# A change to a kernel

A Trainium2 kernel in raw Bass. Each change is traced through the code before it is run; then its result is given, and at the end why.

## The kernel

This version passes the check below. Parts that the changes do not touch are left out, as marked.

~~~python
from contextlib import ExitStack
import concourse.bass as bass
from concourse import mybir
F32 = mybir.dt.float32
F32R = mybir.dt.float32r
U32 = mybir.dt.uint32
ROW = 516
RSTD_AT, SHIFT_AT, MIX_AT = 512, 513, 514
I32 = mybir.dt.int32
ALU = mybir.AluOpType
ACT = mybir.ActivationFunctionType
AX = mybir.AxisListType
ds = bass.ds
P = 128
CH = 512
EPS = 1e-5
HEADS, DH = 16, 32
HG = P // DH
WIDEST = 30.0
# ... lines 20 to 31 stand in the diff
AHEAD_TILES = 2
SHIFT_PART = 2
TERMS = ((0, 0), (0, 1), (1, 0))
PIECE_ENDS = (1, 4, 7, 10, 13, 16, 19, 22)
def build_program(nc, x, ctxT, Wq, bq, Wk, bk, Wv, bv, Wo, bo, WeT, be, WrT, br, out):
    L, D = x.shape
    S = ctxT.shape[1]
    KT = D // P
    NG = HEADS // HG
    NC = L // CH
    NSC = -(-S // CH)
    NT = -(-S // P)
    SP_ = NT * P
    LAST = S - (NT - 1) * P
    NE = br.shape[0]
    SCALE = float(DH) ** -0.5
    TPC = CH // P
    def dram(name, shape, dt):
        return nc.dram_tensor(name, shape, dt, kind="Internal").ap()
    kh_d = dram("kh_scratch", [P, NG, SP_], F32)
    kl_d = dram("kl_scratch", [P, NG, SP_], F32)
    v_d = dram("v_scratch", [P, NT, D], F32)
    qh_d = dram("qh_scratch", [P, NG, L], F32)
    ql_d = dram("ql_scratch", [P, NG, L], F32)
    shift_d = dram("shift_scratch", [HG, NG, L], F32)
    o_d = dram("o_scratch", [HEADS, P, KT, 2 * P], F32)
    table = dram("token_rows", [L, 2 * ROW], F32)
    ctx = ExitStack()
    with ctx:
        def sb(name, shape, dt, where=None):
            return (where or ctx).enter_context(nc.sbuf_tensor(name, shape, dt))
        def sem(name):
            return ctx.enter_context(nc.semaphore(name))
        psum = ctx.enter_context(nc.psum_tensor("psum", [P, 8, CH], F32))
# ... lines 66 to 81 left out
        wo_lo_ready = sem("wo_lo_ready")
# ... lines 83 to 85 left out
        last = last_results(sb, sem, dram, shared_rows, o_d, o_stored)
# ... lines 87 to 94 left out
def projections(nc, mem, sb0, sem, psum, ident, ident_ready, unbounded, g):
    L, D, S, KT, NG, NC, NSC, NT, LAST, TPC = (g[n] for n in "L D S KT NG NC NSC NT LAST TPC".split())
    x, ctxT, kh_d, kl_d, v_d, qh_d, ql_d, SCALE = (g[n] for n in "x ctxT kh_d kl_d v_d qh_d ql_d SCALE".split())
    last_w = S - (NSC - 1) * CH
    with mem:
        def sb(name, shape, dt):
            return sb0(name, shape, dt, mem)
# ... lines 102 to 188 left out
        with nc.Block() as block:
            @block.sync
            def _(sp):
# ... lines 192 to 208 left out
                def store_kv(c, b, w):
# ... lines 210 to 216 left out
                    else:
# ... lines 218 to 220 left out
                        sp.dma_start(v_d[0:LAST, ds(c * TPC + full, 1), :], v_sb[b][0:LAST, full:full + 1, :]).then_inc(v_stored[b], 16)
# ... lines 222 to 258 left out
            def _(pool):
# ... lines 260 to 273 left out
                pool.tensor_tensor(w_lo[2][:], w_raw[2][:], w_hi[2][:].bitcast(F32), ALU.subtract).then_inc(wq_lo_ready, 1)
# ... lines 275 to 285 left out
            def _(act):
                for k in range(KT):
                    last = k == KT - 1
                    act.wait_ge(first_in[k], 32)
                    act.activation(w_hi[0][:, k, :], w_raw[0][:, k, :], ACT.Copy).then_inc(w_hi_ready if last else first_hi, 1)
                    act.activation(a_hi[0][:, k, :], raw[0][:, k, :], ACT.Copy).then_inc(c_hi if last else first_hi, 1)
                def ctx_chunk(c, b, i, w):
                    act.wait_ge(c_in[b], 16 * (i + b))
                    act.wait_ge(v_mm, (c - 1) * TPC)
                    act.activation(a_hi[b][:, :, 0:w], raw[b][:, :, 0:w], ACT.Copy).then_inc(c_hi, 1)
# ... lines 296 to 302 left out
                act.activation(w_hi[1][:], w_raw[1][:], ACT.Copy).then_inc(w_hi_ready, 1)
                act.wait_ge(w_in[2], 16)
                act.activation(w_hi[2][:], w_raw[2][:], ACT.Copy).then_inc(w_hi_ready, 1)
# ... lines 306 to 319 left out
                def x_split(c, b):
                    for k in range(KT):
                        act.wait_ge(x_turned, c * KT + (k + 1))
                        act.activation(a_hi[b][:, k, :], psum[:, k, :], ACT.Copy).then_inc(x_hi, 1)
# ... lines 324 to 345 left out
            def _(dve):
                def w_low(n):
                    dve.wait_ge(w_hi_ready, n + 1)
                    dve.tensor_tensor(w_lo[n][:], w_raw[n][:], w_hi[n][:].bitcast(F32), ALU.subtract).then_inc(w_lo_ready, 1)
                def ctx_low(c, b, w):
                    dve.wait_ge(c_hi, c + 1)
                    dve.tensor_tensor(a_lo[b][:, :, 0:w], raw[b][:, :, 0:w], a_hi[b][:, :, 0:w].bitcast(F32),
                                      ALU.subtract).then_inc(c_lo, 1)
                def k_low(c, b, w):
                    for j in range(NG):
                        dve.wait_ge(k_hi, c * NG + (j + 1))
                        dve.scalar_tensor_tensor(out=o_lo[b][:, j, 0:w], in0=psum[:, j, 0:w], scalar=bk_col[:, j:j + 1],
                                                 in1=o_hi[b][:, j, 0:w].bitcast(F32), op0=ALU.add, op1=ALU.subtract).then_inc(k_lo, 1)
                def v_chunk(c, b, i, w):
                    dve.wait_ge(v_stored[b], i * 16)
                    for t in range(-(-w // P)):
                        n = min(P, w - t * P)
                        dve.wait_ge(v_mm, c * TPC + (t + 1))
                        dve.tensor_tensor(v_sb[b][0:n, t, :], psum[0:n, 4 + t, :], bv_all[0:n, :], ALU.add).then_inc(v_out, 1)
                        if t == min(1, w // P - 1):
                            search(k_norms, c, K_SUM_BANK, w, k_summed, k_searched)
                def search(norms_of, c, bank, w, summed, searched):
                    dve.wait_ge(summed, c + 1)
                    dve.tensor_reduce(norms_of[:, ds(c, 1)], psum[:, bank, 0:w], AX.X, ALU.max).then_inc(searched, 1)
                for k in range(KT):
                    last = k == KT - 1
                    for wanted, now, ready in ((2 * k + 1, w_hi_ready, w_lo_ready), (2 * k + 2, c_hi, c_lo)):
                        dve.wait_ge(now if last else first_hi, 1 if last else wanted)
                        raw_k, hi_k, lo_k = (w_raw[0], w_hi[0], w_lo[0]) if ready is w_lo_ready else (raw[0], a_hi[0], a_lo[0])
                        dve.tensor_tensor(lo_k[:, k, :], raw_k[:, k, :], hi_k[:, k, :].bitcast(F32), ALU.subtract).then_inc(ready if last else first_lo, 1)
# ... lines 376 to 392 left out
                def ln(c, b, i):
# ... lines 394 to 408 left out
                    dve.tensor_scalar(var[:], mv[:, :, 1], EPS, None, ALU.add).then_inc(var_ready, 1)
# ... lines 410 to 420 left out
                def x_low(c, b):
                    for k in range(KT):
                        dve.wait_ge(x_hi, c * KT + (k + 1))
                        dve.tensor_tensor(a_lo[b][:, k, :], psum[:, k, :], a_hi[b][:, k, :].bitcast(F32),
                                          ALU.subtract).then_inc(x_lo, 1)
                def q_low(c, b, js):
                    for j in js:
                        dve.wait_ge(q_hi, c * NG + (j + 1))
                        dve.scalar_tensor_tensor(out=o_lo[b][:, j, :], in0=psum[:, 4 + j, :], scalar=bq_col[:, j:j + 1],
                                                 in1=o_hi[b][:, j, :].bitcast(F32), op0=ALU.add, op1=ALU.subtract).then_inc(q_lo, 1)
# ... lines 431 to 450 left out
                dve.tensor_reduce(k_norm[:], k_norms[:], AX.X, ALU.max).then_inc(fold, 1)
                dve.tensor_reduce(q_norm[:], q_norms[:], AX.X, ALU.max).then_inc(fold, 1)
# ... lines 453 to 455 left out
                dve.tensor_reduce(widest[:], psum[0:1, K_SUM_BANK, 0:P], AX.X, ALU.max).then_inc(fold, 1)
# ... lines 457 to 459 left out
                dve.tensor_scalar(too_wide[:], too_wide[:], -1.0, 1.0, ALU.mult, ALU.add).then_inc(fold, 1)
# ... lines 461 to 464 left out
            def _(pe):
                def products(bank, m, n, lhs, rhs):
                    terms = [(k, a, b) for k in range(KT) for a, b in ((0, 0), (0, 1), (1, 0))]
                    for q, (k, a, b) in enumerate(terms):
                        mm = pe.matmul(psum[0:m, bank, 0:n], lhs[a](k), rhs[b](k), start=q == 0, stop=q == len(terms) - 1)
                    return mm
                def sum_squares(c, bank, w, squared, summed):
                    pe.wait_ge(squared, (c + 1) * NG)
                    for j in range(NG):
                        mm = pe.matmul(psum[:, bank, 0:w], of_head[:, j, :], squares[:, j, 0:w], start=j == 0, stop=j == NG - 1)
# ... lines 475 to 491 left out
                for k in range(KT):
                    last = k == KT - 1
                    if not last:
# ... lines 495 to 499 left out
                    for j in range(NG):
                        terms = ((w_hi, a_hi), (w_hi, a_lo), (w_lo, a_hi))
                        for n, (W, A) in enumerate(terms):
                            mm = pe.matmul(psum[:, j, :], W[0][:, k, j * P:(j + 1) * P], A[0][:, k, :],
                                           start=k == 0 and n == 0, stop=last and n == len(terms) - 1)
                        if last:
# ... lines 506 to 547 left out
                        turn(c + 1, 1 - b)
                    q_products(c, b, range(half, NG))
                q_chunks(pe, q_chunk)
                pe.wait_ge(q_searched, NC - 1)
                sum_squares(NC - 1, Q_SUM_BANK, CH, q_squared, q_summed)
                pe.wait_ge(fold, 3)
# ... lines 554 to 565 stand in the diff
    o_left = sem("o_left")
    o_final = sem("o_final")
    return locals()
def load_queries(sp, g, b, it, count):
    for part, src in enumerate((g["qh_d"], g["ql_d"])):
        sp.dma_start(g["q_st"][b][:, part, :].bitcast(F32), src.rearrange("p j l -> p (j l)")[:, ds(it * CH, CH)]).then_inc(count, 16)
# ... lines 572 to 581 left out
def split_attended_high(act, g, i):
# ... lines 583 to 585 left out
    act.activation(attended_parts(g["q_st"], i)[0], attended(g["q_st"], i // 2)[:, :, i % 2, :].bitcast(F32), ACT.Copy).then_inc(g["attended_high"], 1)
def split_attended_low(dve, g, i):
    hi, lo = attended_parts(g["q_st"], i)
    dve.wait_ge(g["attended_high"], i + 1)
    dve.tensor_tensor(lo, attended(g["q_st"], i // 2)[:, :, i % 2, :].bitcast(F32), hi.bitcast(F32), ALU.subtract).then_inc(g["attended_low"], 1)
def project_rows(pe, psum, g, i, bank):
# ... lines 592 to 596 left out
    pe.matmul(psum[:, bank, :], picks, bo, start=True, stop=False)
    for t, (j, A, W) in enumerate(terms):
        mm = pe.matmul(psum[:, bank, :], A[:, j, :], W[:, j, :], start=False, stop=t == len(terms) - 1)
    mm.then_inc(g["wo_mm"], 1)
def store_result(eng, a, j, c):
    place = a["o_d"].rearrange("n (a d) k r -> n d a k r", d=DH)
    b, k = c % 2, c // 2
# ... lines 604 to 623 stand in the diff
    o = a["o_sb"][it % 2]
    dve.tensor_tensor(o, o, a["recip"], ALU.mult).then_inc(a["o_final"], 1)
def attention(nc, mem, sb0, sem, psum, unbounded, g):
    S, SP_, NG, NC, NT, LAST, SCALE, D, L = (g[n] for n in "S SP_ NG NC NT LAST SCALE D L".split())
    kh_d, kl_d, v_d, qh_d, ql_d, shift_d = (g[n] for n in "kh_d kl_d v_d qh_d ql_d shift_d".split())
    NIT = NG * NC
    NT = NT - 1
    REST = HG * LAST
    REST_ROWS = 2 * DH + REST
    STEPS = NT + 1
# ... lines 634 to 645 stand in the diff
        v_st = sb("v_st", [P, NT, P], F32)
        ones = sb("ones", [P, DH], F32)
        bo_raw = sb("bo_raw", [P, D], F32)
        rest_k_raw = sb("rest_k_raw", [P, NG, 2, LAST], F32)
        rest_k = sb("rest_k", [P, NG, 2, 3 * DH], F32R)
# ... lines 651 to 653 left out
        rest_ones = sb("rest_ones", [REST_ROWS, P], F32R)
        rest_mask = sb("rest_mask", [REST_ROWS, P], F32)
        rest_probs = sb("rest_probs", [REST_ROWS, CH], F32)
        rest_split = sb("rest_split", [REST_ROWS, CH], F32R)
        probs = sb("probs", [P, P_RING, HG, CH], F32)
        even_sums = [sb(f"even_sums{b}", [P, HG, CH], F32) for b in range(2)]
        odd_sums = sb("odd_sums", [P, HG, CH], F32)
        pile = sb("pile", [P, HG, CH], F32)
        wo_raw = even_sums[1]
        recip, o_sb = (results[n] for n in "recip o_sb".split())
# ... lines 664 to 666 left out
        cuts = [0, *PIECE_ENDS, NT]
        pieces = [(a, b - a) for a, b in zip(cuts, cuts[1:])]
        K_PIECES = len(pieces)
        piece_of = {a: n for n, (a, _) in enumerate(pieces)}
        filled = sem("filled")
        picks_filled = sem("picks_filled")
# ... lines 673 to 679 stand in the diff
        ma_q_in = sem("ma_q_in")
        ma_mm = sem("ma_mm")
        ma_max = sem("ma_max")
        ma_neg = sem("ma_neg")
        ma_fold = sem("ma_fold")
# ... lines 685 to 688 left out
        first_k_in = sem("first_k_in")
        first_v_in = sem("first_v_in")
        s_ready = sem("s_ready")
        first_done = sem("first_done")
        piled = sem("piled")
# ... lines 694 to 700 stand in the diff
        bo_high_ready, rest_in = g["bo_high_ready"], g["rest_in"]
# ... lines 702 to 714 stand in the diff
        def p_slot(it, t):
            return (it * NT + t) % P_RING
        def add_of(t):
            i = summed.index(t)
            return max(i - 2, i % 2)
# ... lines 720 to 726 left out
        with nc.Block() as block:
            @block.gpsimd
            def _(pool):
# ... lines 730 to 734 left out
                def pile_up(it, i):
                    t = PILED[i]
                    pool.wait_ge(exp_done, it * STEPS + place(t) + 1)
                    if i == 0:
                        if it > 0:
                            pool.wait_ge(added, it * adds)
                        pool.dma_start(out=pile[:], in_=probs[:, p_slot(it, t)]).then_inc(piled, 16)
# ... lines 742 to 760 stand in the diff
                    load_queries(sp, g, b, it, q_in[b])
                    if shifted:
                        load_shift(sp, g, b, it, q_in[b])
                def keys(j, before, n):
                    a, m = pieces[n]
                    if before is not None:
                        sp.wait_ge(s_ready, before * STEPS + place(a + m - 1) + 1)
                    sp.wait_ge(k_in[n % 2], 32 * (arrivals(j, n) - 1))
                    load_k(sp, j, a * P, piece_end(n) - a * P, k_in[n % 2])
                def values(j, before, n):
                    a, m = pieces[n]
                    if before is not None:
                        sp.wait_ge(pv_done, before * NT + (a + m))
                    sp.wait_ge(v_in[n % 2], 16 * (arrivals(j, n) - 1))
                    sp.dma_start(v_st[:, a:a + m, :], v_d[:, a:a + m, ds(j * P, P)]).then_inc(v_in[n % 2], 16)
                def result(it):
                    j, c = divmod(it, NC)
                    sp.wait_ge(o_final, it + 1)
                    store_result(sp, results, j, c)
                def fill_table(i):
                    rows = slice(i * L // FILL_ITS, (i + 1) * L // FILL_ITS)
                    sp.dma_start(g["table"][rows, ROW:ROW + D], g["x"][rows, :]).then_inc(g["table_filled"], 16)
                    sp.dma_start(g["table"][rows, ROW + D:2 * ROW], g["x"][rows, 0:ROW - D]).then_inc(g["table_filled"], 16)
                def step(it, shifted):
# ... lines 785 to 796 left out
                    if it + 2 < NIT:
                        sp.wait_ge(s_ready, (it + 1) * STEPS)
# ... lines 799 to 801 left out
                def weighted(shifted):
                    if shifted:
                        load_k(sp, 0, 0, piece_end(0), first_k_in)
                    for n in range(1, K_PIECES):
# ... lines 806 to 809 left out
                        if n == REST_AFTER:
                            sp.wait_ge(filled, FILLS)
                            for o in (0, DH, 2 * DH):
                                for h in range(HG):
                                    sp.dma_start(rest_raw[o + h * LAST:o + (h + 1) * LAST, :, h * DH:(h + 1) * DH],
                                                 v_d[0:LAST, NT, :].rearrange("p (j x) -> p j x", j=NG)[:, :, h * DH:(h + 1) * DH]).then_inc(rest_in, 16)
# ... lines 816 to 821 left out
                    sp.wait_ge(s_ready, (NIT - 1) * STEPS)
# ... lines 823 to 825 left out
                for part, src in enumerate((kh_d, kl_d)):
                    sp.dma_start(rest_k_raw[:, :, part, :], src[:, :, S - LAST:S]).then_inc(rest_k_in, 16)
# ... lines 828 to 848 left out
                sp.wait_ge(s_ready, NIT * STEPS)
# ... lines 850 to 852 left out
            @block.scalar
            def _(act):
                act.preload_act_table(ACT.Exp)
                def fetch(it):
                    act.wait_ge(pv_done, (it + 1) * NT)
# ... lines 858 to 883 stand in the diff
                            act.wait_ge(wo_in, 16)
                            act.activation(wo_hi, wo_raw[:], ACT.Copy).then_inc(wo_hi_ready, 1)
                        if it == 0 and t == REST_V_TILE:
                            act.wait_ge(rest_in, 16 * 3 * HG)
                            act.wait_ge(rest_v_stage, 3)
                            act.activation(rest_v[:], rest_raw[:], ACT.Copy).then_inc(rest_v_stage, 1)
                        if it == 1 and t == BO_TILE:
                            act.wait_ge(small_in, 48)
                            act.activation(bo_pair[:, 0:D], bo_raw[:], ACT.Copy).then_inc(bo_high_ready, 1)
                        act.wait_ge(s_ready, it * STEPS + place(t) + 1)
                        if it * NT + t >= P_RING:
                            was, u = divmod(it * NT + t - P_RING, NT)
                            act.wait_ge(pv_done, was * NT + u + 1)
                            if u in PILED:
                                act.wait_ge(piled, 16 * (was * len(PILED) + PILED.index(u) + 1))
                            else:
# ... lines 900 to 907 stand in the diff
                split_attended_high(act, g, 1)
                fetch(NIT - 1)
            @block.vector
            def _(dve):
                dve.memset(rest_raw[:], 0.0).then_inc(filled, 1)
# ... lines 913 to 920 left out
                for h in range(HG):
                    dve.memset(rest_shift[h * DH:h * DH + 1, :].rearrange("p (o x) -> p o x", x=DH)[:, :, h * LAST:(h + 1) * LAST].bitcast(F32), 1.0).then_inc(filled, 1)
                dve.wait_ge(filled, FILLS)
                for o in (0, DH):
                    dve.tensor_tensor(rest_mask[o:o + REST, :].rearrange("p (h d) -> p h d", d=DH),
                                      ident[o:o + REST, o:o + REST:2].unsqueeze(2).to_broadcast([REST, HG, DH]),
                                      ident[o:o + REST, o + 1:o + REST:2].unsqueeze(2).to_broadcast([REST, HG, DH]), ALU.add).then_inc(rest_v_stage, 1)
                dve.wait_ge(rest_v_stage, 2)
                dve.tensor_copy(rest_ones[:], rest_mask[:]).then_inc(rest_v_stage, 1)
                with dve.If(dve.value_load(unbounded[0:1, 0:1], min_val=0, max_val=1) == 1):
                    with dve.Fori(0, NIT) as it:
                        k = 0
                        for t in range(TPC):
                            for h in range(HG):
                                for half in range(2):
# ... lines 936 to 938 left out
                                    dve.tensor_reduce(mx[:, t, h, half:half + 1],
                                                      psum[:, 4 * half:8, :].rearrange("p b n -> p (b n)")[:, 0:w], AX.X, ALU.max).then_inc(ma_max, 1)
# ... lines 941 to 946 left out
                def rest_places(h):
                    return rest_k[h * DH:(h + 1) * DH].rearrange("p j a (o x) -> p (j a) o x", x=DH)[:, :, :, h * LAST:(h + 1) * LAST]
                def build_rest_keys():
                    dve.wait_ge(rest_k_in, 32)
                    for h in range(HG):
                        dve.tensor_copy(rest_places(h), rest_k_raw[h * DH:(h + 1) * DH].rearrange("p j a x -> p (j a) x").unsqueeze(2)
                                        .to_broadcast([DH, NG * 2, 3, LAST])).then_inc(rest_k_built, 1)
                def add(it, k):
                    t = summed[k + 2]
# ... lines 956 to 962 stand in the diff
                        dve.wait_ge(added, it * adds + k - 1)
                    a = probs[:, p_slot(it, summed[k])] if k < 2 else into[:]
                    nc.vector.tensor_tensor(into[:], a, probs[:, p_slot(it, t)], ALU.add).then_inc(added, 1)
                def merge(it):
                    total = even_sums[it % 2]
                    dve.wait_ge(added, it * adds + tile_adds)
                    nc.vector.tensor_tensor(total[:], total[:], odd_sums[:], ALU.add).then_inc(added, 1)
                    dve.wait_ge(added, it * adds + tile_adds + 1)
                    dve.wait_ge(piled, 16 * (it + 1) * len(PILED))
# ... lines 972 to 981 stand in the diff
                        add(it, k)
                        if it > 0:
                            if k == INVERT_AT:
                                invert_sums(dve, results, it - 1)
                            if k == NORMALISE_AT:
                                normalise(dve, results, it - 1)
# ... lines 988 to 991 left out
                for it in range(NIT):
                    if it == 1:
                        dve.wait_ge(wo_lo_ready, 1)
# ... lines 995 to 997 left out
            def _(pe):
                def products(it, t, h, term, start, stop):
                    part, of = TERMS[term]
                    rows = slice(h * DH, (h + 1) * DH)
                    return nc.tensor.matmul(psum[:, bank(t, h), :], k_st[rows, part, t * P:(t + 1) * P], q_st[it % 2][rows, of, :], start=start, stop=stop)
                def scores(it, t, shifted):
# ... lines 1004 to 1009 left out
                    if t == REST_TILE:
                        pe.wait_ge(exp_done, it * STEPS + REST_TILE)
                    elif it * NT + t >= 1:
                        pe.wait_ge(first_done, it * NT + t)
                    for term in range(len(TERMS)):
                        last = term == len(TERMS) - 1 and not shifted
                        for h in range(HG):
                            mm = products(it, t, h, term, term == 0, last)
                    if shifted:
                        for h in range(HG):
                            row = slice(h * DH, h * DH + 1)
                            mm = nc.tensor.matmul(psum[:, bank(t, h), :], shift_ones[row, :], q_st[it % 2][row, SHIFT_PART, :], start=False, stop=True)
                    mm.then_inc(s_ready, 1)
                def rest_scores(it, shifted):
                    b, j = it % 2, it // NC
                    pe.wait_ge(exp_done, it * STEPS + REST_TILE - 1)
                    if it == 0:
                        pe.wait_ge(rest_k_built, HG)
                    for term, (part, of) in enumerate(TERMS):
                        mm = nc.tensor.matmul(psum[0:REST_ROWS, REST_BANK, :], rest_k[:, j, part, 0:REST_ROWS], q_st[b][:, of, :],
                                              start=term == 0, stop=term == len(TERMS) - 1 and not shifted)
                    if shifted:
                        mm = nc.tensor.matmul(psum[0:REST_ROWS, REST_BANK, :], rest_shift[:, 0:REST_ROWS], q_st[b][:, SHIFT_PART, :], start=False, stop=True)
                    mm.then_inc(s_ready, 1)
                def weigh_rest(it):
                    pe.wait_ge(rest_ready, it + 1)
                    if it == 0:
                        pe.wait_ge(rest_v_stage, 5)
                    nc.tensor.matmul(psum[:, O_BANK, :], rest_v[:, it // NC, :], rest_split[:], start=False, stop=False)
                def over_keys(bank, lhs, rhs, start, stop):
                    for h in range(HG):
                        mm = nc.tensor.matmul(psum[h * DH:(h + 1) * DH, bank, :], lhs(h), rhs(h), start=start, stop=stop)
                    return mm
                def weigh(it, t):
# ... lines 1044 to 1046 left out
                        n = piece_of[t]
                        pe.wait_ge(v_in[n % 2], 16 * arrivals(it // NC, n))
                    pe.wait_ge(exp_done, it * STEPS + place(t) + 1)
                    if t == 0:
                        pe.wait_ge(o_left, it)
                    p = p_slot(it, t)
# ... lines 1053 to 1059 stand in the diff
                    if t >= NT:
                        it, t = it + 1, t - NT
# ... lines 1062 to 1069 stand in the diff
                        if it == 0 and t == 0:
                            for u in range(AHEAD_TILES):
                                ahead(0, u, shifted)
                        ahead(it, t + AHEAD_TILES, shifted)
                        if t == REST_AT:
# ... lines 1075 to 1077 left out
                with pe.If(pe.value_load(unbounded[0:1, 0:1], min_val=0, max_val=1) == 1):
                    with pe.Fori(0, NG) as j:
                        with pe.Fori(0, NC) as c:
# ... lines 1081 to 1084 left out
                            for t in range(TPC):
                                for h in range(HG):
                                    rows = slice(h * DH, (h + 1) * DH)
                                    for half in range(2):
# ... lines 1089 to 1093 left out
                                        for b in range(4 * half, min(4 * half + 4, -(-S // CH))):
                                            w = min(CH, S - b * CH)
                                            for term, (part, of) in enumerate(TERMS):
                                                mm = pe.matmul(psum[:, b, 0:w], q_st[0][rows, of, t * P:(t + 1) * P],
                                                               k_st[rows, part, b * CH:b * CH + w], start=term == 0, stop=term == len(TERMS) - 1)
# ... lines 1099 to 1105 left out
                pe.wait_ge(wo_lo_ready, 2)
                pe.wait_ge(exp_done, NIT * STEPS)
                project_rows(pe, psum, g, 0, 0)
                sum_probs(NIT - 1, LAST_SUM_BANK)
def routed_experts(nc, sb, sem, psum, ident, g):
    L, D, KT, NE = (g[n] for n in "L D KT NE".split())
# ... lines 1112 to 1118 left out
    before = sb("picked_before", [P, NTL + 1, K, NE], F32R)
# ... lines 1120 to 1133 left out
def route_tokens(nc, mem, sb0, sem, psum, ident, g, h):
    D, KT, NG, NE = (g[n] for n in "D KT NG NE".split())
    x, WeT, wr, br_all = (g[n] for n in "x WeT wr br_all".split())
    small_in, results, psum_sums = g["small_in"], g["last"], psum[:, 7, :]
    LAST = (HEADS // HG) * (g["L"] // CH) - 1
    STORES = HG * 16
    NTL, K, table, we_hi, we_lo, picked, before, mix = (h[n] for n in "NTL K table we_hi we_lo picked before mix".split())
    lane, number, own, rows_stored = (h[n] for n in "lane number own rows_stored".split())
    mix_ready, mix_stored = h["mix_ready"], h["mix_stored"]
    G4 = 4
    NGR = NTL // G4
    TURN = 2
    ROUTE, SHARE, SCALE, CHOOSE, COUNT, EXPS, WEIGHTS = 6, 7, 5, 8, 10, 10, 11
    STEPS = (NGR - 1) * G4 + WEIGHTS + 1
# ... lines 1148 to 1151 left out
    with mem:
        def sb(name, shape, dt):
            return sb0(name, shape, dt, mem)
        we_raw = [sb(f"we_raw{b}", [P, D], F32) for b in range(RING)]
        xb = [sb(f"xb{b}", [P, D], F32) for b in range(RING)]
        rows = [sb(f"rows{b}", [P, G4, ROW], F32) for b in range(2)]
# ... lines 1158 to 1160 left out
        all_one = rows[1][:, 0, 0:P]
# ... lines 1162 to 1175 left out
        total = sb("total", [P, G4], F32)
# ... lines 1177 to 1201 left out
        def split_low(eng, n, done):
            k, e = piece(n)
            eng.wait_ge(we_hi_ready, n + 1)
            eng.tensor_tensor(we_lo[:, k, e, :], we_raw[n % RING][:], we_hi[:, k, e, :].bitcast(F32), ALU.subtract).then_inc(done, 1)
        with nc.Block() as block:
            @block.sync
            def _(sp):
                def load_x(i):
                    sp.dma_start(xb[i % RING][:], x[i * P:(i + 1) * P, :]).then_inc(x_in[i % RING], 16)
                def store_rows(q):
                    sp.wait_ge(rows_ready, q + 1)
                    sp.dma_start(table[q * G4 * P:(q + 1) * G4 * P, 0:MIX_AT].rearrange("(u p) c -> p u c", p=P),
                                 rows[q % 2][:, :, 0:MIX_AT]).then_inc(rows_stored[q % 2], 16)
# ... lines 1215 to 1249 left out
            def _(act):
                def split_high(n):
                    k, e = piece(n)
                    act.wait_ge(we_in[n % RING], 16 * (n // RING + 1))
                    act.activation(we_hi[:, k, e, :], we_raw[n % RING][:], ACT.Copy).then_inc(we_hi_ready, 1)
# ... lines 1255 to 1259 left out
                def copy_turned(i):
# ... lines 1261 to 1264 left out
                    act.activation(turned_rows[:, :, u * P:(u + 1) * P], psum[:, T_BANK + i % 2, :].rearrange("p (k n) -> p k n", k=KT),
                                   ACT.Copy).then_inc(copied, 1)
                def copy_parts(q):
# ... lines 1268 to 1270 left out
                    act.activation(parts[:], psum[:, PART_BANK, :], ACT.Copy).then_inc(parts_copied, 1)
# ... lines 1272 to 1278 left out
                act.wait_ge(results["o_final"], LAST + 1)
                store_result(act, results, HEADS // HG - 1, LAST % (g["L"] // CH))
                for i in range(STEPS):
# ... lines 1282 to 1285 left out
                    if i == TURN:
                        act.wait_ge(results["o_stored"], (LAST + 1) * STORES)
# ... lines 1288 to 1302 left out
            def _(dve):
# ... lines 1304 to 1308 left out
                def residual(i):
# ... lines 1310 to 1314 left out
                    row = rows[q % 2][:, u, 0:D]
                    dve.tensor_tensor(row, psum[:, i % WO_BANKS, :], xb[i % RING][:], ALU.add).then_inc(y_done, 1)
# ... lines 1317 to 1319 left out
                def spread(q):
# ... lines 1321 to 1326 left out
                    dve.tensor_scalar(var[:], mv[:, :, 1], EPS, None, ALU.add).then_inc(var_ready, 1)
                def scale(q):
# ... lines 1329 to 1331 left out
                    step(dve.tensor_scalar(tmp[:], tmp[:], -0.5, 1.5, ALU.mult, ALU.add))
                    step(dve.tensor_tensor(rows[q % 2][:, :, RSTD_AT], rstd[:], tmp[:], ALU.mult))
                    dve.scalar_tensor_tensor(out=rows[q % 2][:, :, SHIFT_AT], in0=mv[:, :, 0], scalar=-1.0, in1=rows[q % 2][:, :, RSTD_AT],
                                             op0=ALU.mult, op1=ALU.mult).then_inc(rows_ready, 1)
                def choose(q):
                    r = rows[q % 2]
# ... lines 1338 to 1340 left out
                    step(dve.tensor_tensor(of_shift[:], of_shift[:], br_all[:].unsqueeze(1).to_broadcast([P, G4, NE]), ALU.add))
# ... lines 1342 to 1344 left out
                    step(dve.tensor_tensor(logits[:], logits[:], of_shift[:], ALU.add))
# ... lines 1346 to 1350 left out
                    dve.tensor_tensor(below[:], top[:], top[:, :, 0:1].to_broadcast([P, G4, 8]), ALU.subtract).then_inc(below_ready, 1)
                def count(q):
# ... lines 1353 to 1360 left out
                    for u in range(q * G4, (q + 1) * G4):
                        step(dve.tensor_tensor(before[:, u + 1], before[:, u].bitcast(F32), picked[:, u].bitcast(F32), ALU.add))
                def weights(q):
                    dve.wait_ge(ex_ready, q + 1)
                    step(dve.tensor_reduce(total[:], below[:], AX.X, ALU.add))
                    step(dve.reciprocal(total[:], total[:]))
                    dve.tensor_tensor(mix[:, q * G4:(q + 1) * G4, :], below[:, :, 0:K], total[:].unsqueeze(2).to_broadcast([P, G4, K]),
                                      ALU.mult).then_inc(mix_ready, 1)
                def beside(i):
# ... lines 1370 to 1374 left out
                    if i == 1:
                        for b in range(2):
                            step(dve.memset(rows[b][:, :, D:ROW], 0.0))
                        dve.wait_ge(counted, 3)
                        step(dve.tensor_scalar(before[:, 0], lane[:, 0:K * NE].rearrange("p (k e) -> p k e", k=K), 0.0, None, ALU.mult))
                    if i == 2:
                        step(dve.tensor_tensor(fold[:], ident[:, 0:NE], ident[:, DH:DH + NE], ALU.add))
                        for k in range(2, KT):
                            ins = dve.tensor_tensor(fold[:], fold[:], ident[:, k * DH:k * DH + NE], ALU.add)
                            if k == KT - 1:
                                ins.then_inc(router_ready, 1)
                            else:
                                step(ins)
                    if i == 3:
                        dve.wait_ge(routed, 1)
                        step(dve.tensor_copy(wr_sums[:], psum[:, R_BANK, 0:NE]))
                split_attended_low(dve, g, 2)
                dve.wait_ge(results["sums_ready"], LAST + 1)
                step(dve.reciprocal(results["recip"], psum_sums))
                dve.wait_ge(results["o_left"], LAST + 1)
                o = results["o_sb"][LAST % 2]
                dve.tensor_tensor(o, o, results["recip"], ALU.mult).then_inc(results["o_final"], 1)
                for i in range(STEPS):
                    if i < NTL:
                        if 0 < i < NTL - 2:
                            split_attended_low(dve, g, i + 2)
# ... lines 1401 to 1404 left out
                    if i < NTL and i % G4 == G4 - 1:
                        spread(i // G4)
# ... lines 1407 to 1415 left out
            def _(pe):
# ... lines 1417 to 1420 left out
                def turn(i):
# ... lines 1422 to 1425 left out
                    for k in range(KT):
                        mm = pe.transpose(psum[:, T_BANK + i % 2, k * P:(k + 1) * P], rows[q % 2][:, u, k * P:(k + 1) * P], ident[:])
# ... lines 1428 to 1445 left out
                for i in range(STEPS):
                    if 0 < i < NTL:
                        project(i)
                    if i == 2:
                        pe.wait_ge(router_ready, 2)
                        pe.wait_ge(results["o_final"], LAST + 1)
# ... lines 1452 to 1460 left out
def mix_experts(nc, mem, sb0, sem, psum, ident, g, h):
    D, KT, NE, L, out = (g[n] for n in "D KT NE L out".split())
    NTL, K, NS, table, we_hi, we_lo, picked, before, mix = (h[n] for n in "NTL K NS table we_hi we_lo picked before mix".split())
    lane, own, mix_stored = (h[n] for n in "lane own mix_stored".split())
    wo = g["wo"]
    G4 = 4
    NGR = NTL // G4
# ... lines 1468 to 1477 left out
    with mem:
        def sb(name, shape, dt):
            return sb0(name, shape, dt, mem)
# ... lines 1481 to 1530 left out
        with nc.Block() as block:
# ... lines 1532 to 1588 left out
            def _(act):
# ... lines 1590 to 1596 left out
                def high(s):
# ... lines 1598 to 1600 left out
                    act.activation(x_hi[s % 2], psum[:, T_BANK + s % 2, :].rearrange("p (k n) -> p k n", k=KT), ACT.Copy).then_inc(xh_done, 1)
                act.wait_ge(counted, 4)
                for b in range(HOLD):
                    act.activation(hold[b][:, 0:ROW].rearrange("p (u n) -> p u n", u=G4),
                                   h["lane_wide"][:].unsqueeze(1).to_broadcast([P, G4, P + 1]), ACT.Copy, scale=0.0).then_inc(counted, 1)
# ... lines 1606 to 1615 left out
            def _(dve):
# ... lines 1617 to 1643 left out
                def low(s):
                    dve.wait_ge(xh_done, s + 1)
                    dve.tensor_tensor(x_lo[s % 2], psum[:, T_BANK + s % 2, :].rearrange("p (k n) -> p k n", k=KT),
                                      x_hi[s % 2].bitcast(F32), ALU.subtract).then_inc(xl_done, 1)
                def biased(s):
# ... lines 1649 to 1653 left out
                    dve.tensor_tensor(res[s % RES][:, 0:D], psum[:, OUT_BANKS[s % 4], :], be_all[:, ds(e, 1), :].rearrange("p o n -> p (o n)"),
                                      ALU.add).then_inc(bias_done, 1)
                def finish(s):
# ... lines 1657 to 1661 left out
                    dve.scalar_tensor_tensor(out=res[s % RES][:, 0:D], in0=res[s % RES][:, 0:D], scalar=hold[s % HOLD][:, MIX_AT + k:MIX_AT + k + 1], in1=rest,
                                             op0=ALU.mult, op1=ALU.add).then_inc(final_done, 1)
# ... lines 1664 to 1789 left out
~~~

## The check

Each version is built for the chip and then run in the instruction-level simulator with its race detector on. The run must end, and the outputs must be finite and agree with the reference within bounds. A version can fail by a data race, a semaphore race, a deadlock, NaN or inf, wrong values, a read of memory that it has not written, or a refusal by the build. The simulator fills memory that was never written with NaN and refuses most reads of bytes that still belong to an earlier tile.

## Change 1, to the kernel above

~~~diff
--- before.py
+++ after.py
@@ -20,12 +20,12 @@
 SLACK = 1.02
 P_RING = 9
 FIRST_BANK, SETS, ATTENDED_BANK = 7, (0, 3), 6
-REST_TILE = 5
+REST_TILE = 2
+FOLDED, REST_KEYS = 16, 2
 PILED = (4, 9, 14, 19)
-REST_LOW_AT, REST_V_AT, REST_AT = 8, 13, 21
-INVERT_AT, NORMALISE_AT = 5, 9
+REST_V_AT, REST_AT = 13, 21
+INVERT_AT, NORMALISE_AT = 11, 15
 WO_AFTER, REST_AFTER = 3, 5
-FETCH_TILE = 1
 FILL_FROM, FILL_ITS = 9, 8
 WO_TILE, REST_V_TILE, BO_TILE = 8, 16, 8
 FIRST_HIGH_TILE, FIRST_LOW_AT = 20, 15
@@ -554,12 +554,11 @@
                 pe.transpose(psum[0:1, K_SUM_BANK, 0:P], norms[:], ident[:]).then_inc(norms_turned, 1)
 def last_results(sb, sem, dram, shared_rows, o_d, o_stored):
     recip, o_sb = shared_rows[:, 0, :], [shared_rows[:, 1 + b, :] for b in range(2)]
-    spread = sb("spread", [P, CH // DH], F32)
-    spread_inv = sb("spread_inv", [P, CH // DH], F32)
-    sum_d, inv_d = (dram(name, [HG, CH], F32) for name in ("sum_scratch", "inv_scratch"))
+    fold_d = [dram(f"fold_scratch{b}", [FOLDED + REST_KEYS, HG, CH], F32) for b in range(2)]
+    inv_d = dram("inv_scratch", [HG, CH], F32)
     sums_ready = sem("sums_ready")
-    sums_copied = sem("sums_copied")
-    bounced = sem("bounced")
+    sums_moved = sem("sums_moved")
+    rest_stored = sem("rest_stored")
     sums_spread = sem("sums_spread")
     inverted = sem("inverted")
     inv_in = sem("inv_in")
@@ -604,20 +603,39 @@
     for h in range(HG):
         eng.dma_start(place[ds(j * HG + h, 1), :, 2 * b:2 * b + 2, ds(k, 1), :].rearrange("o d a x r -> (o d) a (x r)"),
                       a["o_sb"][c % 2][h * DH:(h + 1) * DH, :].rearrange("p (a r) -> p a r", a=2)).then_inc(a["o_stored"], 16)
+MOVES = {P // 2: 0, P // 4: 1, P // 8: 2, "store": 3, "inverse": 4}
+def moved(it, what):
+    return 16 * (it * len(MOVES) + MOVES[what] + 1)
+def fold_sums(pool, a, it, total, rows):
+    if 2 * rows in MOVES:
+        pool.wait_ge(a["sums_moved"], moved(it, 2 * rows))
+    pool.dma_start(out=total[0:rows], in_=total[rows:2 * rows], accum_op=ALU.add).then_inc(a["sums_moved"], 16)
+def store_folded(pool, a, it, total):
+    pool.wait_ge(a["sums_moved"], moved(it, FOLDED))
+    pool.dma_start(a["fold_d"][it % 2][0:FOLDED], total[0:FOLDED]).then_inc(a["sums_moved"], 16)
+def store_rest(pool, a, it, rest_probs, REST, LAST):
+    rows = a["fold_d"][it % 2][FOLDED:].rearrange("x h q -> h x q")
+    for h in range(HG):
+        pool.dma_start(rows[h], rest_probs[h * LAST:(h + 1) * LAST, :]).then_inc(a["rest_stored"], 16)
 def spread_sums(pool, a, it):
-    pool.wait_ge(a["sums_copied"], it + 1)
-    pool.dma_start(a["sum_d"], a["recip"][0:P:DH, :]).then_inc(a["bounced"], 16)
-    pool.wait_ge(a["bounced"], it * 32 + 16)
-    pool.dma_start(a["spread"][:], a["sum_d"].rearrange("h (p f) -> (h p) f", p=DH)).then_inc(a["sums_spread"], 16)
+    pool.wait_ge(a["sums_moved"], moved(it, "store"))
+    pool.wait_ge(a["rest_stored"], 16 * HG * (it + 1))
+    for h in range(HG):
+        pool.dma_start(a["spread"][h * DH:(h + 1) * DH], a["fold_d"][it % 2][:, h, :].rearrange("r (p f) -> p r f", p=DH)).then_inc(a["sums_spread"], 16)
+def store_inverses(pool, a, it):
+    pool.wait_ge(a["inverted"], 2 * (it + 1))
+    pool.dma_start(a["inv_d"].rearrange("h (p f) -> (h p) f", p=DH), a["spread_inv"][:]).then_inc(a["sums_moved"], 16)
 def broadcast_inverses(pool, a, it):
-    pool.wait_ge(a["inverted"], it + 1)
-    pool.dma_start(a["inv_d"].rearrange("h (p f) -> (h p) f", p=DH), a["spread_inv"][:]).then_inc(a["bounced"], 16)
-    pool.wait_ge(a["bounced"], it * 32 + 32)
+    pool.wait_ge(a["sums_moved"], moved(it, "inverse"))
+    if it > 0:
+        pool.wait_ge(a["o_final"], it)
     for h in range(HG):
         pool.dma_start(a["recip"][h * DH:(h + 1) * DH, :], a["inv_d"][h:h + 1, :].to_broadcast([DH, CH])).then_inc(a["inv_in"], 16)
 def invert_sums(dve, a, it):
-    dve.wait_ge(a["sums_spread"], it * 16 + 16)
-    dve.reciprocal(a["spread_inv"][:], a["spread"][:]).then_inc(a["inverted"], 1)
+    dve.wait_ge(a["sums_spread"], (it + 1) * (16 * HG))
+    dve.tensor_reduce(a["spread_sum"][:], a["spread"][:].rearrange("p r f -> p f r"), AX.X, ALU.add).then_inc(a["inverted"], 1)
+    dve.wait_ge(a["inverted"], 2 * it + 1)
+    dve.reciprocal(a["spread_inv"][:], a["spread_sum"][:]).then_inc(a["inverted"], 1)
 def normalise(dve, a, it):
     dve.wait_ge(a["inv_in"], it * (16 * HG) + 16 * HG)
     dve.wait_ge(a["o_left"], it + 1)
@@ -634,12 +652,13 @@
     FILLS = 8 + HG
     ident = g["ident"]
     O_BANK, LAST_SUM_BANK = ATTENDED_BANK, FIRST_BANK
-    results = g["last"]
     TPC = CH // P
     STORES = HG * 16
     with mem:
         def sb(name, shape, dt):
             return sb0(name, shape, dt, mem)
+        results = {**g["last"], "spread": sb("spread", [P, FOLDED + LAST, CH // DH], F32),
+                   "spread_sum": sb("spread_sum", [P, CH // DH], F32), "spread_inv": sb("spread_inv", [P, CH // DH], F32)}
         k_st = sb("k_st", [P, 2, S], F32R)
         q_st = g["q_st"]
         shift_ones = sb("shift_ones", [P, P], F32R)
@@ -673,7 +692,6 @@
         rest_v_stage = sem("rest_v_stage")
         rest_high = sem("rest_high")
         rest_ready = sem("rest_ready")
-        rest_used = sem("rest_used")
         rest_k_in = sem("rest_k_in")
         rest_k_built = sem("rest_k_built")
         ma_k_in = sem("ma_k_in")
@@ -694,7 +712,8 @@
         exp_done = sem("exp_done")
         pv_done = sem("pv_done")
         added = sem("added")
-        sums_ready, sums_copied, o_final, o_left = (results[n] for n in "sums_ready sums_copied o_final o_left".split())
+        sums_ready, o_final, o_left, sums_moved, rest_stored = (
+            results[n] for n in "sums_ready o_final o_left sums_moved rest_stored".split())
         small_in, wo_in, wo_hi_ready, wo_lo_ready, o_stored = (
             g[n] for n in "small_in wo_in wo_hi_ready wo_lo_ready o_stored".split())
         wo_hi, wo_lo, wr, bo_pair, br_all = (g[n] for n in "wo_hi wo_lo wr bo_pair br_all".split())
@@ -702,13 +721,12 @@
         def load_k(sp, j, first, n, count):
             for part, src in enumerate((kh_d, kl_d)):
                 sp.dma_start(k_st[:, part:part + 1, first:first + n].bitcast(F32), src[:, ds(j, 1), first:first + n]).then_inc(count, 16)
-        assert STEPS % 2 == 0 and LAST == 2
+        assert STEPS % 2 == 0 and LAST == REST_KEYS
         def place(t):
             return t + (t >= REST_TILE)
         def bank(t, h):
             return SETS[place(t) % 2] + h - 1 if h else FIRST_BANK
         REST_BANK = SETS[REST_TILE % 2]
-        SUM_BANK = REST_BANK + 1
         summed = [t for t in range(NT) if t not in PILED]
         tile_adds = len(summed) - 2
         adds = tile_adds + 2
@@ -742,19 +760,42 @@
                     else:
                         pool.wait_ge(piled, 16 * (it * len(PILED) + i))
                         pool.dma_start(out=pile[:], in_=probs[:, p_slot(it, t)], accum_op=ALU.add).then_inc(piled, 16)
+                def split_rest(it):
+                    pool.wait_ge(exp_done, it * STEPS + REST_TILE + 1)
+                    store_rest(pool, results, it, rest_probs, REST, LAST)
+                    if it > 0:
+                        pool.wait_ge(pv_done, (it - 1) * NT + REST_AT + 1)
+                    pool.tensor_copy(rest_split[:], rest_probs[:]).then_inc(rest_high, 1)
+                    pool.wait_ge(rest_high, it + 1)
+                    pool.tensor_tensor(rest_split[DH:DH + REST, :], rest_probs[DH:DH + REST, :],
+                                       rest_split[DH:DH + REST, :].bitcast(F32), ALU.subtract).then_inc(rest_ready, 1)
+                    pool.wait_ge(rest_ready, it + 1)
                 for it in range(NIT):
+                    total = even_sums[(it - 1) % 2]
+                    if it > 0:
+                        pool.wait_ge(added, it * adds)
+                        fold_sums(pool, results, it - 1, total, P // 2)
+                    split_rest(it)
                     pile_up(it, 0)
                     if it > 0:
-                        spread_sums(pool, results, it - 1)
-                        broadcast_inverses(pool, results, it - 1)
+                        fold_sums(pool, results, it - 1, total, P // 4)
+                        fold_sums(pool, results, it - 1, total, P // 8)
+                        store_folded(pool, results, it - 1, total)
                     else:
                         pool.wait_ge(wo_hi_ready, 1)
                         pool.tensor_tensor(wo_lo, wo_raw[:], wo_hi.bitcast(F32), ALU.subtract).then_inc(wo_lo_ready, 1)
-                    for i in range(1, len(PILED)):
-                        pile_up(it, i)
+                    pile_up(it, 1)
+                    if it > 0:
+                        spread_sums(pool, results, it - 1)
+                    pile_up(it, 2)
+                    if it > 0:
+                        store_inverses(pool, results, it - 1)
+                        broadcast_inverses(pool, results, it - 1)
+                    pile_up(it, 3)
                     if it == 2:
                         pool.wait_ge(bo_high_ready, 1)
                         pool.tensor_tensor(bo_pair[DH:2 * DH, 0:D], bo_raw[DH:2 * DH, :], bo_pair[DH:2 * DH, 0:D].bitcast(F32), ALU.subtract).then_inc(wo_lo_ready, 1)
+                        pool.wait_ge(wo_lo_ready, 2)
             @block.sync
             def _(sp):
                 def queries(it, b, shifted):
@@ -858,26 +899,18 @@
                     if it > 1:
                         act.wait_ge(o_stored, (it - 1) * STORES)
                     act.activation(o_sb[it % 2], psum[:, O_BANK, :], ACT.Copy).then_inc(o_left, 1)
-                def copy_sums(it):
-                    act.wait_ge(sums_ready, it + 1)
-                    if it > 0:
-                        act.wait_ge(o_final, it)
-                    act.activation(recip, psum[:, SUM_BANK, :], ACT.Copy).then_inc(sums_copied, 1)
                 def rest(it):
                     act.wait_ge(s_ready, it * STEPS + REST_TILE + 1)
                     if it > 0:
                         act.wait_ge(rest_ready, it)
+                        act.wait_ge(rest_stored, 16 * HG * it)
                     act.activation(rest_probs[:], psum[0:REST_ROWS, REST_BANK, :], ACT.Exp, bias=-WIDEST, scale=SCALE).then_inc(exp_done, 1)
-                    act.wait_ge(exp_done, it * STEPS + REST_TILE + 1)
-                    if it > 0:
-                        act.wait_ge(rest_used, it)
-                    act.activation(rest_split[:], rest_probs[:], ACT.Copy).then_inc(rest_high, 1)
                 def step(it):
                     for t in range(NT):
                         if t == REST_TILE:
+                            if it > 0:
+                                fetch(it - 1)
                             rest(it)
-                            if it > 0:
-                                copy_sums(it - 1)
                         if t == FIRST_HIGH_TILE and it == NIT - 1:
                             split_attended_high(act, g, 0)
                         if it == 0 and t == WO_TILE:
@@ -900,8 +933,6 @@
                                 act.wait_ge(added, was * adds + add_of(u) + 1)
                         p = p_slot(it, t)
                         act.activation(probs[:, p, 0, :], psum[:, FIRST_BANK, :], ACT.Exp, bias=-WIDEST, scale=SCALE).then_inc(first_done, 1)
-                        if t == FETCH_TILE and it > 0:
-                            fetch(it - 1)
                         act.activation(probs[:, p, 1:HG, :], psum[:, bank(t, 1):bank(t, 1) + HG - 1, :], ACT.Exp, bias=-WIDEST, scale=SCALE).then_inc(exp_done, 1)
                 for it in range(NIT):
                     step(it)
@@ -956,7 +987,7 @@
                     into = odd_sums if k % 2 else even_sums[it % 2]
                     dve.wait_ge(exp_done, it * STEPS + place(t) + 1)
                     if k == 0 and it > 1:
-                        dve.wait_ge(sums_ready, it - 1)
+                        dve.wait_ge(sums_moved, moved(it - 2, "store"))
                     if k == 1 and it > 0:
                         dve.wait_ge(added, it * adds - 1)
                     if k > 1:
@@ -972,10 +1003,6 @@
                     nc.vector.tensor_tensor(total[:], total[:], pile[:], ALU.add).then_inc(added, 1)
                 def step(it):
                     for k in range(tile_adds):
-                        if k == REST_LOW_AT:
-                            dve.wait_ge(rest_high, it + 1)
-                            dve.tensor_tensor(rest_split[DH:DH + REST, :], rest_probs[DH:DH + REST, :],
-                                              rest_split[DH:DH + REST, :].bitcast(F32), ALU.subtract).then_inc(rest_ready, 1)
                         if k == REST_V_AT and it == 0:
                             dve.wait_ge(rest_v_stage, 4)
                             dve.tensor_tensor(rest_v[2 * DH:], rest_raw[2 * DH:], rest_v[2 * DH:].bitcast(F32), ALU.subtract).then_inc(rest_v_stage, 1)
@@ -1053,7 +1080,7 @@
                     over_keys(O_BANK, lambda h: v_st[:, t, h * DH:(h + 1) * DH], lambda h: probs[:, p, h, :], t == 0,
                               t == NT - 1).then_inc(pv_done, 1)
                 def sum_probs(it, bank):
-                    nc.tensor.matmul(psum[:, bank, :], rest_ones[:], rest_split[:], start=True, stop=False).then_inc(rest_used, 1)
+                    nc.tensor.matmul(psum[:, bank, :], rest_ones[:], rest_split[:], start=True, stop=False)
                     pe.wait_ge(added, (it + 1) * adds)
                     over_keys(bank, lambda h: ones[:], lambda h: even_sums[it % 2][:, h, :], False, True).then_inc(sums_ready, 1)
                 def ahead(it, t, shifted):
@@ -1062,8 +1089,6 @@
                     if it < NIT:
                         if t == REST_TILE:
                             rest_scores(it, shifted)
-                            if it > 0:
-                                sum_probs(it - 1, SUM_BANK)
                         scores(it, t, shifted)
                 def step(it, shifted):
                     for t in range(NT):
~~~

### Trace

1. The hunks in order.
   - Constants: `REST_TILE` 5→2, `FOLDED, REST_KEYS = 16, 2` added, `REST_LOW_AT` and `FETCH_TILE` gone, `INVERT_AT` 11, `NORMALISE_AT` 15.
   - `last_results`: `fold_d[2]` in DRAM replaces `sum_scratch`; semaphores `sums_moved` and `rest_stored` replace `sums_copied` and `bounced`; `spread` and `spread_inv` leave.
   - Pool helpers: `MOVES`, `moved`, `fold_sums`, `store_folded`, `store_rest`, a new `spread_sums`, `store_inverses`, `broadcast_inverses`; DVE `invert_sums` now reduces, then inverts.
   - `attention`: `results` rebuilt with `spread` [128,18,16], `spread_sum`, `spread_inv`; `rest_used`, `SUM_BANK`, `copy_sums` removed.
   - Pool loop: `split_rest`, folds, stores, broadcasts. ACT: `fetch` moved to before `rest`. DVE: wait on `sums_moved`, low split removed. PE: `rest_used` increment gone, and `sum_probs(it - 1, SUM_BANK)` removed from `ahead`.

2. `REST_TILE = 2` and the banks. Place 0 uses banks 0-2, place 1 banks 3-5, the rest bank 0 at place 2, tile 2 (place 3) banks 3-5, tile 3 (place 4) banks 0-2. Rest scores wait `exp_done` `it * STEPS + 1`, so place 0 has been read. Tile 2 waits `it * STEPS + 2`, so place 1 and bank 7 are free. Tile 3 waits `first_done` `it*NT + 3`, and that activation follows the rest's Exp in ACT's strict FIFO. No bank is written early.

3. `fetch(it - 1)` before `rest(it)`: could PE and ACT wait on each other? At t = 0 PE issues rest scores and tile 2 on `exp_done` of places 0 and 1 only, then `weigh(it, 0)` waits `o_left`. ACT's fetch waits `pv_done` `it * NT`, whose matmuls were issued before. The cycle does not exist.

4. `sums_moved` counts, five DMAs a trip. For it = 0: fold 64 gives 16; fold 32 waits 16; fold 16 waits 32; the store waits 48; spread waits 64; the inverse store gives 80, and the broadcast waits 80. Next trip's first fold starts at 80. One of these DMAs is in flight at a time, so no wait can be met by another's partial increments. The first fold follows `pool.wait_ge(added, it * adds)`, after both merge adds. DVE overwrites `even_sums[it % 2]` only after `moved(it - 2, "store")`.

5. Shapes. `fold_d[b][16:]` is [2,4,512]; `rows[h]` is [2,512] against two rows of `rest_probs`. Spread reads [18,512] as [32,18,16] into 32 partitions of `spread`. The reduce over r gives [128,16], matching `spread_sum`. `spread` has all 18 rows written before it is read: 16 by the folded store and 2 by `store_rest`, both waited on.

6. `rest_stored`: spread for it-1 waits 64·it while `store_rest(it)` may be in flight; can the later DMAs fill the count? ACT waits `16 * HG * it` before `rest(it)`, and Pool issues `store_rest(it)` only after that Exp's `exp_done`. The earlier four had landed by then.

7. `split_rest` on Pool reads SBUF only. The subtraction starts at partition 32 and waits `rest_high`, which covers the Q7 caveat about consecutive Pool instructions. Rewriting `rest_split` waits `pv_done` `(it-1)*NT + REST_AT + 1`; whether `weigh_rest` precedes that tile's `weigh` is in lines left out.

8. Pool order against DVE and the probability ring. Pool runs pile 1, spread, pile 2 (tile 14), then waits `inverted`. With piece ends at 22 and NT odd for even STEPS, NT = 23 is a likely value. DVE inverts after k = 11, which adds tile 16; ACT's tile 16 needs slot 7 freed, an ordinary add. Tile 14's slot is next wanted at tile 23. Then the broadcast feeds `normalise` at k = 15, below the 17 adds that NT = 23 would give. No knot here.

9. Last trip's `store_rest(NIT-1)`: ACT waits at most 64·(NIT-1), spread likewise, and Pool ends with `pool.wait_ge(wo_lo_ready, 2)`. No printed line waits for 64·NIT, though `rest_probs` belongs to `mem`, released after the block. Whether later buffers cover those bytes, and what the block's end drains, is not printed. A possible race remains.

10. Removed block in PE: which increments went with `sum_probs(it - 1, SUM_BANK)`? It ends in `.then_inc(sums_ready, 1)` on the last of the four matmuls. Before the change, `ahead` called it for it = 1 to NIT-1, giving NIT-1 increments, and the tail `sum_probs(NIT - 1, LAST_SUM_BANK)` gave one more: NIT in total. After it only the tail call is left, so `sums_ready` ends at 1.

11. Who still waits on `sums_ready`? `copy_sums` is gone and DVE's `add` now uses `sums_moved`. In `route_tokens`, unchanged: `dve.wait_ge(results["sums_ready"], LAST + 1)`, where `LAST = (HEADS // HG) * (g["L"] // CH) - 1`. HEADS // HG is 4, so the wait is for 4·NC, at least 4. `results` there is `g["last"]`, and attention's new dict copies the same semaphore object, so no second counter exists.

12. Could a hidden line make up the count? The passing version's calls summed to exactly NIT, the number waited for, so an extra unseen increment would have overrun it, and unseen lines are unchanged. The wait cannot be met. DVE stops before the last reciprocal; `o_final` never reaches LAST + 1; ACT waits on it in `act.wait_ge(results["o_final"], LAST + 1)`, and PE does at i = 2.

13. Weighing. The fold path holds through every trip. The stale `LAST + 1` on a semaphore that now counts to 1 stops the router phase on every schedule. The unawaited last store is only a possible race, dependent on address overlap and the block's end. The forecast is a hang.

Verdict before the run: it deadlocks (chance of passing: 3 in 100).

### Result

The version deadlocked.

~~~text
DeadlockException: Deadlock detected!
simulate(): machine quiescent with 7 timeline(s) still parked — deadlock:
  The program has branches, so an instruction said to be still to come may never run.
  Core 0: DVE is stuck at I-46217 (Reciprocal, kernel.py:1418): sums_ready (Sem160) is 1 and must be >= 32. Everything found on this core that adds to it has run; PE I-45667 (Matmult, kernel.py:1068) is the last in program order.
  Core 0: PL is stuck at I-45791 (TensorTensor, kernel.py:1230): we_hi_ready (Sem209) is 0 and must be >= 2. ACT I-45896 (Activation, kernel.py:1279) would add 1, but comes 4 instructions after I-45891, where ACT is stuck; 31 more instructions would add to it.
  Core 0: ACT is stuck at I-45891 (DMACopy, kernel.py:604): o_final (Sem167) is 31 and must be >= 32. DVE I-46220 (TensorTensor, kernel.py:1421) would add 1, but comes 2 instructions after I-46217, where DVE is stuck.
  Core 0: PE is stuck at I-46977 (EventSemaphore, just before kernel.py:1478): router_ready (Sem225) is 0 and must be >= 2. DVE I-46229 (TensorCopy, kernel.py:1398) would add 1, but comes 7 instructions after I-46217, where DVE is stuck; 2 more instructions would add to it.
  Core 0: SP is stuck at I-45691 (DMACopy, kernel.py:1235): y_done (Sem215) is 0 and must be >= 1. DVE I-46223 (TensorTensor, kernel.py:1341) would add 1, but comes 4 instructions after I-46217, where DVE is stuck; 31 more instructions would add to it.
~~~

## Trying a fix

Steps 10 to 12 found it: at kernel.py:1418 DVE needs `sums_ready` >= 32, `LAST + 1`, but the only remaining call, in the tail, adds 1. The router must wait for that one. Step 9's unawaited last store is closed as well, by a wait after Pool's loop.

~~~diff
--- before.py
+++ after.py
@@ -797,4 +797,5 @@
                         pool.tensor_tensor(bo_pair[DH:2 * DH, 0:D], bo_raw[DH:2 * DH, :], bo_pair[DH:2 * DH, 0:D].bitcast(F32), ALU.subtract).then_inc(wo_lo_ready, 1)
                         pool.wait_ge(wo_lo_ready, 2)
+                pool.wait_ge(rest_stored, 16 * HG * NIT)
             @block.sync
             def _(sp):
@@ -1415,5 +1416,5 @@
                         step(dve.tensor_copy(wr_sums[:], psum[:, R_BANK, 0:NE]))
                 split_attended_low(dve, g, 2)
-                dve.wait_ge(results["sums_ready"], LAST + 1)
+                dve.wait_ge(results["sums_ready"], 1)
                 step(dve.reciprocal(results["recip"], psum_sums))
                 dve.wait_ge(results["o_left"], LAST + 1)
~~~

The tail's last matmul supplies the 1, so the reciprocal still follows the finished sums, and `o_final` can reach 32. Pool's new wait is for 64 per trip over 32 trips, 2048, exactly what `store_rest` adds, and nothing those DMAs need comes after it. The risk is a fault in the router phase or wrong values from the folded sums, which the deadlock would have hidden; the folding path traced clean, so a pass is likely. Chance of passing: 85 in 100.

The patched version passed the check.

The run confirms that a count of 1 lets the program end with right values; the patched version was not run on a chip. Waiting for the tail's 1 cures the fault and gives up no part of the change. The last trip's `store_rest` could be skipped instead of adding Pool's wait, as no printed line reads its rows.

## Why change 1 failed

A wait above the sum of all increments never ends, on any schedule; this follows from the code. Before the change, each iteration's sum raised the semaphore once, so a wait for as many as there are iterations was met exactly. A chip would hang too; the Trainium skill's page on debugging hangs names unsatisfiable semaphore waits as a cause.

The trace in hindsight. The trace's forecast was right, and steps 10 to 12 decided it.

Step 6 holds: ACT's wait for `16 * HG * it` precedes the Exp whose `exp_done` lets Pool issue `store_rest(it)`, so the first 64·it had landed before the spread for it-1 waits for them. Step 5 misnames a buffer: the folded store and `store_rest` write the 18 rows of `fold_d`, from which `spread` is then loaded; its conclusion holds.

Step 8 guessed NT = 23 from unprinted shapes. Its "slot 7" is the slot of tile 7, which `p_slot` makes ring slot 7 only where `it * NT` is a multiple of 9; the wait it describes, for an ordinary add of tile 7, stands. Step 12's argument against a hidden increment does not hold: the wait is for at least `LAST + 1`, so a count above it could also have passed. The message settles the point, with `sums_ready` at 1 and every increment found already run. Step 12 also has PE waiting on `o_final` at i = 2; PE stopped one line earlier, on `router_ready`, which the stuck DVE would have raised. Step 9 is false in "Pool ends with `pool.wait_ge(wo_lo_ready, 2)`": that wait stands under `if it == 2:`, and Pool's last trip ends with `pile_up(it, 3)`; that no printed line waits for 64·NIT was true of the failing version. Steps 7 and 9 left doubts on omitted lines. The patched version leaves the `weigh_rest` order as it was and awaits the last `store_rest`; its pass does not show whether that store was a race before, and a pass in the simulator is not a run on a chip.

To carry over. When a removed call carried a semaphore increment, recount the increments that remain against every wait on that semaphore, including waits in later phases that reach it through another dictionary, as `results["sums_ready"]` does here.
